# A change to a kernel

A Trainium2 kernel in raw Bass. Each change is traced through the code before it is run; then its result is given, and at the end why.

## The inputs

From the reference program:

~~~python
kernel_name = 'mk_decoder_preln_d1_seqx_r8_2b5367'
~~~

The reference program's inputs, by name, type and shape:

~~~text
x: float32 [16, 64, 512]
ctx_4096: float32 [16, 64, 512]
mask_1x1xSxS2_ff0: float32 [1, 1, 64, 64]
L0_xattn_Wq: float32 [4096, 512]
L0_xattn_Wk: float32 [1024, 512]
L0_xattn_Wv: float32 [1024, 512]
L0_xattn_Wo: float32 [512, 4096]
L0_xattn_q_norm_w: float32 [128]
L0_xattn_k_norm_w: float32 [128]
L0_ffn_gate_w: float32 [16, 512]
L0_ffn_bias: float32 [16]
L0_ffn_Wg: float32 [16, 256, 512]
L0_ffn_Wu: float32 [16, 256, 512]
L0_ffn_Wd: float32 [16, 512, 256]
L0_ffn_Sg: float32 [256, 512]
L0_ffn_Su: float32 [256, 512]
L0_ffn_Sd: float32 [512, 256]
~~~

## The kernel

This version passes the check below. Parts that the changes do not touch are left out, as marked.

~~~python
from contextlib import ExitStack
import concourse.bass as bass
from concourse import mybir
F32 = mybir.dt.float32
F16 = mybir.dt.float16
I32 = mybir.dt.int32
ALU = mybir.AluOpType
ACT = mybir.ActivationFunctionType
AX = mybir.AxisListType
P = 128
B, S, D = 16, 64, 512
T = B * S
NT = T // P
KC = D // P
H, G, HD = 32, 8, 128
HG = H // G
E, I = 16, 256
TOPK = 4
SHARED = E
IC = I // P
SW = 112
TS = 2 * SW
TILES = (T * TOPK + E * (TS - 1)) // TS
NS = 2 * TILES
NTK = NT * TOPK
# ... lines 26 to 29 left out
WS = 64.0
NEG = -1e30
HALF = D // 2
LG = 8
# ... lines 34 to 37 left out
def decoder_kernel(nc, x_half, ctx_t, mask, wq, wkv, wo, qk_norm, gate_t, bias, wgu, wd, h_rows, out):
    with ExitStack() as ctx:
        def sb(name, shape, dt=F32):
            return ctx.enter_context(nc.sbuf_tensor(name, shape, dt))
        def sem(name):
            return ctx.enter_context(nc.semaphore(name))
        ps = ctx.enter_context(nc.psum_tensor("ps", [P, 8, BANK], F32))
        ident = sb("ident", [P, P])
# ... lines 46 to 49 left out
        eps_q = sb("eps_q", [P, 1])
        mask_sb = sb("mask_sb", [P, S])
        norm_sb = sb("norm_sb", [P, 2])
        wqk = sb("wqk", [P, 1])
        gate_st = sb("gate_st", [P, KC, E])
        gate_hi = sb("gate_hi", [P, KC, E], F16)
        gate_lo = sb("gate_lo", [P, KC, E], F16)
# ... lines 57 to 75 left out
        reg_b = sb("reg_b", [P, 4096])
        reg_c = sb("reg_c", [P, 4096])
        xh = reg_x[:, :].rearrange("p (n l) -> p n l", n=B)
        hq = reg_h[:, :].rearrange("p (l n) -> p l n", n=B)
# ... lines 80 to 82 left out
        ctx_st = reg_c[:, :].rearrange("p (k t) -> p k t", k=KC)
# ... lines 84 to 116 left out
        rq = sb("rq", [P, 32])
# ... lines 118 to 122 left out
        wgu_st = [reg[:, 0:2048].rearrange("p (k n) -> p k n", k=KC) for reg in (reg_c, reg_x)]
        wd_st = [reg[:, 2048:3072].rearrange("p (k n) -> p k n", k=IC) for reg in (reg_c, reg_x)]
        wgu_hi, wgu_lo = (wq_hi, wo_hi), (wq_lo, wo_lo)
        wd_hi = [w.rearrange("p (k n) -> p k n", k=IC) for w in (flat(wkv_hi), reg_x[:, 3072:3584].bitcast(F16))]
        wd_lo = [w.rearrange("p (k n) -> p k n", k=IC) for w in (flat(wkv_lo), reg_x[:, 3584:4096].bitcast(F16))]
        z_hi = reg_a[:, 0:1024].bitcast(F16).rearrange("p (c t) -> p c t", c=IC)
        z_lo = reg_a[:, 1024:2048].bitcast(F16).rearrange("p (c t) -> p c t", c=IC)
# ... lines 130 to 136 stand in the diff
            return [region[:, col + i * words:col + (i + 1) * words].bitcast(dt) if dt != F32 else
                    region[:, col + i * words:col + (i + 1) * words] for i in range(2)]
        tz_hi = [w.rearrange("p (c s) -> p c s", c=IC) for w in pair(reg_b, 0, IC * TS, F16)]
        tz_lo = [w.rearrange("p (c s) -> p c s", c=IC) for w in pair(reg_b, IC * TS, IC * TS, F16)]
        tsilu, tz32 = (w.rearrange("p (c s) -> p c s", c=IC) for w in pair(reg_b, 2 * IC * TS, IC * TS))
# ... lines 142 to 148 left out
        sel = sb("sel", [P, NT, E], F16)
        wsum = sb("wsum", [P, NT])
        cw = sb("cw", [P, NT, E])
# ... lines 152 to 157 stand in the diff
        tok_no = sb("tok_no", [P, NT])
        dump_no = sb("dump_no", [P, NS])
        before = sb("before", [P, E, E])
        offs = sb("offs", [P, NT + 1, E])
# ... lines 162 to 174 left out
        need, is_eid, slot, slot_hi, slot_lo, slot_rest, slot_a, slot_b, dump, row_f = carve(
# ... lines 176 to 185 left out
        ctx_in, mask_in, small_in = sem("ctx_in"), sem("mask_in"), sem("small_in")
        wq_in, wkv_in, wo_in = sem("wq_in"), sem("wkv_in"), sem("wo_in")
        wgu_in = [sem(f"wgu_in{i}") for i in range(2)]
        wd_in = [sem(f"wd_in{i}") for i in range(2)]
        zeroed, consts, dve_consts = sem("zeroed"), sem("consts"), sem("dve_consts")
        chain = sem("chain")
        ctx_hi_done, ctx_split = sem("ctx_hi_done"), sem("ctx_split")
        stats1, swapped, var_ready, lnvar_ready, rstd_ready = (
            sem("stats1"), sem("swapped"), sem("var_ready"), sem("lnvar_ready"), sem("rstd_ready"))
        h1_done, x_plus_h = sem("h1_done"), sem("x_plus_h")
        qT1_ps, qT1_done = sem("qT1_ps"), sem("qT1_done")
        gram, s1_shift, e1_done, p1_done = sem("gram"), sem("s1_shift"), sem("e1_done"), sem("p1_done")
        diag_zero, diag_done, h2_done = sem("diag_zero"), sem("diag_done"), sem("h2_done")
        msg, x1_done, x1_moved = sem("msg"), sem("x1_done"), sem("x1_moved")
        h_done, hT_ps, hT_hi_done, hT_split = sem("h_done"), sem("hT_ps"), sem("hT_hi_done"), sem("hT_split")
        wq_hi_done, wq_split = sem("wq_hi_done"), sem("wq_split")
        wkv_hi_done, wkv_split = sem("wkv_hi_done"), sem("wkv_split")
        wo_hi_done, wo_split = sem("wo_hi_done"), sem("wo_split")
        s_ps, q_ps, k_ps, v_ps = sem("s_ps"), sem("q_ps"), sem("k_ps"), sem("v_ps")
        ssq_q_ps, ssq_k_ps, pT_ps, pv_ps, o_ps = (
            sem("ssq_q_ps"), sem("ssq_k_ps"), sem("pT_ps"), sem("pv_ps"), sem("o_ps"))
        q_hi_done, sq32_done, sq_hi_done, sq_split, q_split = (
            sem("q_hi_done"), sem("sq32_done"), sem("sq_hi_done"), sem("sq_split"), sem("q_split"))
        scaled, masked, max_done, shifted, exp_done = (
            sem("scaled"), sem("masked"), sem("max_done"), sem("shifted"), sem("exp_done"))
# ... lines 211 to 217 left out
        ln_q, rq_done, ln_k, rk_done, o_added = (
            sem("ln_q"), sem("rq_done"), sem("ln_k"), sem("rk_done"), sem("o_added"))
        gate_hi_done, gate_split, logits, sig_exp, cw_done = (
            sem("gate_hi_done"), sem("gate_split"), sem("logits"), sem("sig_exp"), sem("cw_done"))
        wgu_hi_done, wgu_split, wd_hi_done, wd_split = (
# ... lines 223 to 226 left out
        numbers, tables, h_stored, cw_stored = sem("numbers"), sem("tables"), sem("h_stored"), sem("cw_stored")
# ... lines 228 to 231 left out
        tT_ps, tT_hi_done, tT_split, cw_slot_done = sem("tT_ps"), sem("tT_hi_done"), sem("tT_split"), sem("cw_slot_done")
        tgu_ps, tsilu_done, tz32_done, tz_hi_done, tz_split = (
            sem("tgu_ps"), sem("tsilu_done"), sem("tz32_done"), sem("tz_hi_done"), sem("tz_split"))
        cw_cmp_done = sem("cw_cmp_done")
        td_ps, y_done = sem("td_ps"), sem("y_done")
        def loaded(r, par):
            return r * 8 + (8 if par else 16)
# ... lines 239 to 250 stand in the diff
        def _(sp):
# ... lines 252 to 257 stand in the diff
            x_pairs = xh.rearrange("p (t b) l -> p t b l", b=2)
            sp.wait_ge(x1_done, 8)
            for half in range(2):
                for b in range(2):
                    sp.dma_start(x_res[b * S:(b + 1) * S, :, half * HALF:(half + 1) * HALF],
                                 x_pairs[half * S:(half + 1) * S, :, b, :]).then_inc(x1_moved, 16)
            with sp.Fori(1, G) as g:
                sp.wait_ge(wq_split, g * KC)
                sp.dma_start(wq_st[:, :, :], wq[g]).then_inc(wq_in, 16)
# ... lines 267 to 278 left out
            def load_expert(n, par):
                e = sp.value_load(eid_int[0:1, bass.ds(n, 1)], min_val=0, max_val=E - 1)
                return (wgu[bass.ds(e, 1), :, :, :].rearrange("o p k n -> p (o k) n"),
                        wd[bass.ds(e, 1), :, :, :].rearrange("o p k n -> p (o k) n"))
            sp.wait_ge(eid_done, 1)
            for r in (1, 2):
                gu_src, d_src = load_expert(r - 1, r % 2)
                if r == 2:
                    sp.wait_ge(wgu_split, KC * (r - 1))
                sp.dma_start(wgu_st[r % 2], gu_src).then_inc(wgu_in[r % 2], 16)
                if r == 2:
                    sp.wait_ge(wd_split, IC * (r - 1))
                sp.dma_start(wd_st[r % 2], d_src).then_inc(wd_in[r % 2], 16)
            for t in range(NT):
                sp.wait_ge(d_added, t + 1)
# ... lines 294 to 307 stand in the diff
            pool.memset(ident[:, :], 0.0).then_inc(zeroed, 1)
            pool.memset(swap[:, :], 0.0).then_inc(zeroed, 1)
# ... lines 310 to 312 left out
            pool.memset(eps_q[:, :], 4096.0 * HD * EPS).then_inc(consts, 1)
# ... lines 314 to 410 left out
            def gather(r, par, copies):
                pool.tensor_copy(from_now[0:SW, par, :], from_row[0:SW, bass.ds((r - 1) * 2, 2)]).then_inc(now, 1)
                pool.wait_ge(now, copies)
                pool.nop(nofuse=True)
                for h in range(2):
                    pool.indirect_dma_start(h_slot[par][0:SW, h, :], None, h_rows, bass.IndirectOffsetOnAxis(
                        ap=from_now[0:SW, par, h:h + 1], axis=0)).then_inc(gathered[par], 16)
            def scatter(r, par, n, copies):
# ... lines 419 to 422 left out
                pool.tensor_copy(to_now[0:SW, par, :], to_row[0:SW, bass.ds((r - 1) * 2, 2)]).then_inc(now, 1)
# ... lines 424 to 426 left out
                pool.nop(nofuse=True)
                for h in range(2):
# ... lines 429 to 440 stand in the diff
                    scatter(r - 2, par, n - 2, ahead + r - 2)
                for c in range(IC):
                    pool.wait_ge(tz_hi_done, 2 * (r - 1) + c + 1)
                    pool.tensor_tensor(tz_lo[par][:, c, :], tz32[:, c, :], tz_hi[par][:, c, :],
# ... lines 445 to 451 stand in the diff
                scatter(r, r % 2, r, TILES + r)
# ... lines 453 to 459 stand in the diff
            act.dma_start(gate_st[:, :, :], gate_t.rearrange("p (k e) -> p k e", k=KC)).then_inc(small_in, 16)
            act.dma_start(bias_sb[:, :], bias).then_inc(small_in, 16)
            def ln_rstd(count, n):
                act.wait_ge(var_ready, count)
                act.activation(lnvar[:, n], lnvar[:, n], ACT.Ln, bias=eps_ln[:, :]).then_inc(lnvar_ready, 1)
# ... lines 465 to 487 stand in the diff
            def first_qT(t):
                act.wait_ge(qT1_ps, t + 1)
                act.activation(qT1[:, 4 * t:4 * t + 4, :], ps[:, 4 + t % 4, :].rearrange("p (j c) -> p j c", c=P),
                               ACT.Copy).then_inc(qT1_done, 1)
            def first_diag(b):
                act.wait_ge(p1_done, b + 1)
                act.wait_ge(diag_zero, 4)
                for k in range(4):
# ... lines 496 to 511 stand in the diff
                               ACT.Copy).then_inc(hT_hi_done, 1)
            def q_parts(p, u):
# ... lines 514 to 516 left out
                act.activation(q_hi[:, j // 2, 8 * th:8 * th + 8, j % 2, :],
                               bank.rearrange("p (b s) -> p b s", s=S), ACT.Copy).then_inc(q_hi_done, 1)
# ... lines 519 to 528 left out
            def probs_hi(i, t):
                act.wait_ge(pT_ps, ev(i, NT, t))
                act.activation(pT_hi[:, t, :], ps[:, 6 + t % 2, 0:256], ACT.Copy).then_inc(pT_hi_done, 1)
            def heads_hi(i, t):
                act.wait_ge(pv_ps, ev(i, NT, t))
                act.activation(o_hi[:, :, t, :, :].rearrange("p h b s -> p b h s"),
                               ps[:, 0:2, 0:256].rearrange("p b (h s) -> p b h s", s=S),
                               ACT.Copy).then_inc(o_hi_done, 1)
# ... lines 537 to 542 left out
            def k_scale(p, th):
                act.wait_ge(ssq_k_ps, ev(p, 2, th))
                act.activation(rk[:, th, :], ps[:, 4 + th, :], ACT.Ln, scale=1.0 / (16 * HD),
                               bias=eps_ln[:, :]).then_inc(ln_k, 1)
                act.wait_ge(ln_k, ev(p, 2, th))
                act.activation(rk[:, th, :], rk[:, th, :], ACT.Exp, scale=-0.5).then_inc(rk_done, 1)
            def k_hi_part(p, th):
                act.wait_ge(k_norm, ev(p, 2, th))
# ... lines 551 to 557 stand in the diff
                act.wait_ge(v_ps, ev(p, 2, th))
                act.activation(v_hi[:, 4 * th:4 * th + 4, :], ps[:, bank, :].rearrange("p (t d) -> p t d", d=HD),
                               ACT.Copy).then_inc(v_hi_done, 1)
            def expert_weights_hi(r, par, c):
                if c == 0:
                    act.wait_ge(wgu_in[par], loaded(r, par))
                act.activation(wgu_hi[par][:, c, :], wgu_st[par][:, c, :], ACT.Copy, scale=WS).then_inc(wgu_hi_done, 1)
# ... lines 565 to 568 left out
            def iteration(i, att, proj, split):
                p = i + 1
                for k in range(8):
# ... lines 572 to 575 left out
                    if att and (4 <= k if proj else k < 4):
                        if k % 4 == 0:
                            act.wait_ge(wo_in, 16 * i + 16)
                            if not proj:
# ... lines 580 to 597 stand in the diff
                    if split and t < KC:
                        if t == 0:
                            act.wait_ge(wq_in, 16 * (i + 3))
                        wq_chunk(t)
                    if att and proj and t in (3, 4):
# ... lines 603 to 615 left out
                if split:
                    act.wait_ge(wkv_in, 16 * (i + 3))
                    wkv_chunk(0)
                    wkv_chunk(1)
            def third_norm(t):
# ... lines 621 to 632 stand in the diff
            iteration(-1, False, True, True)
            with act.Fori(0, G - 2) as i:
                iteration(i, True, True, True)
            iteration(G - 2, True, True, False)
# ... lines 637 to 641 left out
            act.activation(score[:, :, :], ps[:, 7, 0:NT * E].rearrange("p (t e) -> p t e", e=E), ACT.Exp,
                           scale=-1.0 / WS).then_inc(sig_exp, 1)
# ... lines 644 to 667 left out
            def weighted(r, par, n, h):
# ... lines 669 to 673 left out
                act.activation(y[par][0:SW, h, :], ps[0:SW, 6 + h, :], ACT.Copy,
                               scale=cw_slot[0:SW, par, h:h + 1]).then_inc(y_done, 1)
            def step(r, par, n):
                more = n < TILES
# ... lines 678 to 705 left out
        def _(dve):
            steps = [0]
            def then(ins):
# ... lines 709 to 719 stand in the diff
                for n in range(B):
                    last = dve.bn_aggr(mv[:, n, :], bnst[:, n, :])
# ... lines 722 to 740 left out
            for n in range(B):
                dve.tensor_scalar(hq[:, :, n], xh[:, n, :], mean[:, n:n + 1], rstd[:, n:n + 1],
                                  ALU.subtract, ALU.mult).then_inc(h1_done, 1)
            def wq_lo_chunk(c):
                dve.scalar_tensor_tensor(wq_lo[:, c, :], wq_st[:, c, :], WS, wq_hi[:, c, :],
                                         ALU.mult, ALU.subtract).then_inc(wq_split, 1)
# ... lines 747 to 763 stand in the diff
                then(dve.tensor_tensor(blocks, ps[:, b, :].rearrange("p (j m) -> p j m", m=32),
                                       blockmask[:, :].unsqueeze(1).to_broadcast([P, 16, 32]), ALU.add))
                then(dve.tensor_reduce(smx[:, b, :], blocks, AX.X, ALU.max))
                dve.tensor_tensor(blocks, blocks, smx[:, b, :].unsqueeze(2).to_broadcast([P, 16, 32]),
                                  ALU.subtract).then_inc(s1_shift, 1)
            def first_probs(b):
                blocks = e1[:, b, :].rearrange("p (j m) -> p j m", m=32)
                dve.wait_ge(e1_done, b + 1)
                then(dve.tensor_reduce(ssum[:, b, :], blocks, AX.X, ALU.add))
# ... lines 773 to 783 stand in the diff
                dve.wait_ge(msg, u + 1)
                part = xl[:, 32 * u:32 * u + 32, :]
                last = dve.tensor_tensor(part, part, ps[:, (u + 4) % 8, :].rearrange("p (l n) -> p l n", n=B),
                                         ALU.add).then_inc(x1_done, 1)
            dve.wait_ge(x1_done, 8)
# ... lines 789 to 792 left out
            def transposed_lo(base, t, bank):
                dve.wait_ge(hT_hi_done, base + t + 1)
                dve.tensor_tensor(hT_lo[:, :, t * P:(t + 1) * P], ps[:, bank, :].rearrange("p (k c) -> p k c", c=P),
                                  hT_hi[:, :, t * P:(t + 1) * P], ALU.subtract).then_inc(hT_split, 1)
            def v_lo_part(p, th, bank):
# ... lines 798 to 814 stand in the diff
                dve.wait_ge(sq32_done, ev(p, 8, u))
                dve.tensor_tensor(q_lo[:, j // 2, 8 * th:8 * th + 8, j % 2, :],
                                  ps[:, 4 + u % 2, :].rearrange("p (b s) -> p b s", s=S),
                                  q_hi[:, j // 2, 8 * th:8 * th + 8, j % 2, :], ALU.subtract).then_inc(q_split, 1)
            def scale_scores(i, b):
                dve.wait_ge(s_ps, ev(i, 4, b))
                if b == 0:
                    dve.wait_ge(rq_done, i + 1)
                dve.tensor_tensor(prob[:, b, :].rearrange("p (g k) -> p g k", k=S),
                                  ps[:, b, :].rearrange("p (g k) -> p g k", k=S),
                                  rq[:, 8 * b:8 * b + 8].unsqueeze(2).to_broadcast([P, 8, S]),
                                  ALU.mult).then_inc(scaled, 1)
            def row_max(i, b):
                dve.wait_ge(masked, ev(i, 4, b))
                dve.tensor_reduce(rowmax[:, b, :], prob[:, b, :].rearrange("p (g k) -> p g k", k=S),
                                  AX.X, ALU.max).then_inc(max_done, 1)
            def normalise(i, b):
                t = prob[:, b, :].rearrange("p (g k) -> p g k", k=S)
                dve.wait_ge(exp_done, ev(i, 4, b))
                dve.tensor_reduce(rowsum[:, b, :], t, AX.X, ALU.add).then_inc(sum_done, 1)
                dve.wait_ge(sum_done, ev(i, 4, b))
                dve.reciprocal(rowinv[:, b, :], rowsum[:, b, :]).then_inc(inv_done, 1)
                dve.wait_ge(inv_done, ev(i, 4, b))
                dve.tensor_tensor(t, t, rowinv[:, b, :].unsqueeze(2).to_broadcast([P, 8, S]),
                                  ALU.mult).then_inc(prob_done, 1)
            def probs_lo(i, t):
                dve.wait_ge(pT_hi_done, ev(i, NT, t))
                dve.tensor_tensor(pT_lo[:, t, :], ps[:, 6 + t % 2, 0:256], pT_hi[:, t, :],
                                  ALU.subtract).then_inc(pT_split, 1)
            def heads_lo(i, t):
                dve.wait_ge(o_hi_done, ev(i, NT, t))
                dve.tensor_tensor(o_lo[:, :, t, :, :].rearrange("p h b s -> p b h s"),
                                  ps[:, 0:2, 0:256].rearrange("p b (h s) -> p b h s", s=S),
                                  o_hi[:, :, t, :, :].rearrange("p h b s -> p b h s"),
                                  ALU.subtract).then_inc(o_split, 1)
# ... lines 850 to 877 left out
            def third_norm(t):
                dve.wait_ge(rstd_ready, 3 + t)
                dve.tensor_scalar(h_tok[:, t, :], x_res[:, t, :], mv[:, t, 0:1], rstd[:, t:t + 1],
                                  ALU.subtract, ALU.mult).then_inc(h_done, 1)
            def wo_lo_chunk(i, c):
                dve.wait_ge(wo_hi_done, ev(i, HG, c))
                dve.scalar_tensor_tensor(wo_lo[:, c, :], wo_st[:, c, :], WS, wo_hi[:, c, :],
                                         ALU.mult, ALU.subtract).then_inc(wo_split, 1)
            def iteration(i, att, proj, split):
                p = i + 1
# ... lines 888 to 908 stand in the diff
                for t in range(NT if att or split else 0):
                    if att and t >= 1:
                        add_output(i, t - 1)
                        if not proj:
# ... lines 913 to 918 stand in the diff
                        dve.wait_ge(wq_hi_done, ev(i + 2, KC, t - 2))
                        wq_lo_chunk(t - 2)
                    if att and proj and t in (5, 6):
# ... lines 922 to 1015 left out
            then(dve.scalar_tensor_tensor(slot_rest[:, :], slot_hi[:, :], -float(HI8 * SW), slot[:, :],
                                          ALU.mult, ALU.add))
            then(dve.tensor_tensor(lo_cmp, slot_rest[:, :].unsqueeze(2).to_broadcast([P, NTK, HI8 - 1]),
                                   lo_steps[:, :].unsqueeze(1).to_broadcast([P, NTK, HI8 - 1]), ALU.is_ge))
            then(dve.tensor_reduce(slot_lo[:, :], lo_cmp, AX.X, ALU.add))
# ... lines 1021 to 1034 stand in the diff
                dve.scalar_tensor_tensor(x_res[:, t, :], ps[:, t % 4, :], 1.0 / WS, x_res[:, t, :],
                                         ALU.mult, ALU.add).then_inc(d_added, 1)
# ... lines 1037 to 1051 left out
            def slots_lo(r, par):
                for j in range(2):
                    dve.wait_ge(tT_hi_done, 2 * (r - 1) + j + 1)
                    dve.tensor_tensor(tT_lo[par][:, 2 * j:2 * j + 2, :],
                                      ps[:, 4 + j, 0:2 * TS].rearrange("p (k s) -> p k s", k=2),
                                      tT_hi[par][:, 2 * j:2 * j + 2, :], ALU.subtract).then_inc(tT_split, 1)
            def gated_up(r, n, c):
                dve.wait_ge(tsilu_done, 2 * (r - 1) + c + 1)
                if n >= 2:
# ... lines 1061 to 1079 stand in the diff
                if more:
                    expert_weights_lo(r + 1, 1 - par, 2)
                    expert_weights_lo(r + 1, 1 - par, 3)
                gated_up(r, n, 1)
# ... lines 1084 to 1092 stand in the diff
            def product(dst, terms, chunks):
                n = len(terms) * len(chunks)
# ... lines 1095 to 1103 left out
            pe.wait_ge(stats1, 1)
            pe.matmul(ps[:, 7, 0:2 * B], swap[:, :], mv[:, :, :].rearrange("p n s -> p (n s)"),
# ... lines 1106 to 1111 stand in the diff
                    for j in range(16):
                        for k in range(4):
                            l0 = LG * (16 * jh + j) + 2 * k
                            q2 = hq[rows, l0:l0 + 2, :].rearrange("p l n -> p (l n)")
# ... lines 1116 to 1129 stand in the diff
                if jh == 1:
                    pe.wait_ge(s1_shift, 4)
# ... lines 1132 to 1138 left out
            def transpose_rows(t):
                pe.wait_ge(h2_done, 2 * t + 2)
                if t >= 4:
                    pe.wait_ge(hT_split, t - 3)
                cols = ps[:, t % 4, :].rearrange("p (h k b c) -> p k b h c", h=2, k=2, b=2)
                for b in range(2):
                    for k in range(2):
                        last = pe.transpose(cols[:, k, b, :, :], h2[:, 2 * t + b, k * P:(k + 1) * P], ident[:, :])
                last.then_inc(hT_ps, 1)
# ... lines 1148 to 1154 left out
            def scores(i, b):
# ... lines 1156 to 1158 left out
                for t in range(2):
                    for m in range(2):
                        for r in range(2):
                            n = 2 * (2 * b + t) + r
                            col = ((t * 2 + m) * 2 + r) * S
# ... lines 1164 to 1190 left out
            def project_v(p, th, bank):
                for t in range(4 * th, 4 * th + 4):
                    rows = slice(t * P, (t + 1) * P)
                    last = product(ps[:, bank, (t % 4) * HD:(t % 4 + 1) * HD],
                                   parts(lambda c: ctx_hi[:, c, rows], lambda c: ctx_lo[:, c, rows],
                                         lambda c: wkv_hi[:, c, HD:2 * HD], lambda c: wkv_lo[:, c, HD:2 * HD]),
                                   range(KC))
                last.then_inc(v_ps, 1)
            def sum_q_squares(p):
                pe.wait_ge(sq_split, 8 * p + 8)
                for t in range(NT):
                    for m in range(2):
# ... lines 1203 to 1209 stand in the diff
            def sum_k_squares(p, th):
                pe.wait_ge(ksq_split, ev(p, 2, th))
                pe.matmul(ps[:, 4 + th, :], ones[:, :], ksq_hi[:, th, :], start=True, stop=False)
                pe.matmul(ps[:, 4 + th, :], ones[:, :], ksq_lo[:, th, :], start=False, stop=True).then_inc(ssq_k_ps, 1)
            def transpose_probs(i, t):
# ... lines 1215 to 1219 left out
                for m in range(2):
                    col = ((t % 2) * 2 + m) * P
# ... lines 1222 to 1235 left out
            def output(i, t):
# ... lines 1237 to 1241 left out
                product(ps[:, 2 + t % 2, :],
# ... lines 1243 to 1245 left out
                        range(HG)).then_inc(o_ps, 1)
            def iteration(i, att, proj, first=False):
                p = i + 1
                if att:
# ... lines 1250 to 1255 stand in the diff
                        if u < 2:
                            if att:
# ... lines 1258 to 1261 left out
                        project_q(p, u)
                    if att:
# ... lines 1264 to 1274 stand in the diff
                        sum_k_squares(p, 0)
                        sum_k_squares(p, 1)
                    heads_out(i, 0)
                    for t in range(NT):
# ... lines 1279 to 1282 left out
                        if proj and t >= 6:
                            pe.wait_ge(ln_k, ev(p, 2, t - 6))
# ... lines 1285 to 1305 stand in the diff
            with pe.Fori(1, G - 1) as i:
                iteration(i, True, True)
            iteration(G - 1, True, False)
            transpose_tokens(NT - 3, 4 + (NT - 3) % 2)
            transpose_tokens(NT - 2, 4 + (NT - 2) % 2)
            def shared_unit(u):
                if u == 0:
                    pe.wait_ge(wgu_split, KC)
# ... lines 1314 to 1400 left out
            def step(r, par, n):
                if n < TILES:
                    transpose_slots(r + 1, 1 - par, n + 1)
                if n == 1:
                    pe.wait_ge(d_added, NT)
                gate_up(r, par, n)
                if n >= 2:
                    down(r - 1, 1 - par, n - 1)
# ... lines 1409 to 1447 left out
~~~

## The check

Each version is built for the chip and then run in the instruction-level simulator with its race detector on. The run must end, and the outputs must be finite and agree with the reference within bounds. A version can fail by a data race, a semaphore race, a deadlock, NaN or inf, wrong values, a read of memory that it has not written, or a refusal by the build. The simulator fills memory that was never written with NaN and refuses most reads of bytes that still belong to an earlier tile.

## Change 1, to the kernel above

~~~diff
--- before.py
+++ after.py
@@ -130,7 +130,6 @@
         silu = reg_a[:, 2048:3072].rearrange("p (u n) -> p u n", u=2)
         z32 = reg_a[:, 3072:4096].rearrange("p (u n) -> p u n", u=2)
         on_b = reg_b[:, 0:NTK * SW // 2].bitcast(F16).rearrange("p (c s) -> p c s", s=SW)
-        on_a = reg_b[:, 2048:2048 + NTK * NS // 2].bitcast(F16).rearrange("p (c s) -> p c s", s=NS)
         on_tok = flat(wq_st)[:, 0:NTK * NS // 2].bitcast(F16).rearrange("p (c s) -> p c s", s=NS)
         def pair(region, col, n, dt=F32):
             words = n if dt == F32 else n // 2
@@ -152,6 +151,7 @@
         below = sb("below", [P, P], F16)
         row_no = sb("row_no", [P, 1])
         count_up = sb("count_up", [P, P])
+        count16 = sb("count16", [P, P], F16)
         tile_steps = sb("tile_steps", [P, NJT])
         hi_steps = sb("hi_steps", [P, HI8])
         lo_steps = sb("lo_steps", [P, HI8 - 1])
@@ -239,12 +239,13 @@
         def slots_read(r, par):
             return r * 16 + (16 if par else 0)
         def rounds(eng, step):
-            for r in range(1, 5):
+            first, last = 4, 4 + (TILES - 3 - 4) // 2 * 2
+            for r in range(1, first + 1):
                 step(r, r % 2, r)
-            with eng.Fori(2, TILES // 2 - 1) as m:
-                step(2 * m + 1, 1, 5)
-                step(2 * m + 2, 0, 6)
-            for r in (TILES - 1, TILES):
+            with eng.Fori(first // 2, last // 2) as m:
+                step(2 * m + 1, 1, first + 1)
+                step(2 * m + 2, 0, first + 2)
+            for r in range(last + 1, TILES + 1):
                 step(r, r % 2, r)
         block = ctx.enter_context(nc.Block())
         @block.sync
@@ -252,6 +253,7 @@
             xh_d = x_half.rearrange("p (n l) -> p n l", n=B)
             for j in range(4):
                 sp.dma_start(xh[:, 4 * j:4 * j + 4, :], xh_d[:, 4 * j:4 * j + 4, :]).then_inc(x_in[j], 16)
+            sp.dma_start(ctx_st, ctx_t.rearrange("p (k t) -> p k t", k=KC)).then_inc(ctx_in, 16)
             sp.dma_start(wq_st[:, :, :], wq[0]).then_inc(wq_in, 16)
             sp.dma_start(wkv_st[:, :, :], wkv[0]).then_inc(wkv_in, 16)
             sp.dma_start(wo_st[:, :, :], wo[0]).then_inc(wo_in, 16)
@@ -294,14 +296,17 @@
                 sp.dma_start(out[t * P:(t + 1) * P, :], x_res[:, t, :]).then_inc(stored, 16)
             for i in range(2):
                 sp.dma_start(out[T + i * SW:T + (i + 1) * SW, :], x_res[0:SW, i, :]).then_inc(stored, 16)
+            def load_round(r, par):
+                gu_src, d_src = load_expert(r - 1, par)
+                sp.wait_ge(wgu_split, (r - 1) * KC)
+                sp.dma_start(wgu_st[par], gu_src).then_inc(wgu_in[par], 16)
+                sp.wait_ge(wd_split, (r - 1) * IC)
+                sp.dma_start(wd_st[par], d_src).then_inc(wd_in[par], 16)
             with sp.Fori(1, TILES // 2) as m:
-                for par in (1, 0):
-                    r = 2 * m + (1 if par else 2)
-                    gu_src, d_src = load_expert(r - 1, par)
-                    sp.wait_ge(wgu_split, (r - 1) * KC)
-                    sp.dma_start(wgu_st[par], gu_src).then_inc(wgu_in[par], 16)
-                    sp.wait_ge(wd_split, (r - 1) * IC)
-                    sp.dma_start(wd_st[par], d_src).then_inc(wd_in[par], 16)
+                load_round(2 * m + 1, 1)
+                load_round(2 * m + 2, 0)
+            if TILES % 2:
+                load_round(TILES, 1)
             sp.wait_ge(scattered, 2 * 16 * TILES)
         @block.gpsimd
         def _(pool):
@@ -429,12 +434,12 @@
                     pool.indirect_dma_start(out, bass.IndirectOffsetOnAxis(ap=to_now[0:SW, par, h:h + 1], axis=0),
                                             y[par][0:SW, h, :], None, compute_op=ALU.add).then_inc(scattered, 16)
             def step(r, par, n):
-                ahead = r + 2
-                if n <= TILES - 2:
-                    pool.wait_ge(tT_ps, 2 * r)
-                    pool.wait_ge(cw_cmp_done, r)
+                ahead = r + 3
+                if n <= TILES - 3:
+                    pool.wait_ge(tT_ps, 2 * r + 2)
+                    pool.wait_ge(cw_cmp_done, r + 1)
                     pool.nop(nofuse=True)
-                    gather(ahead, par, ahead + (r - 3 if n >= 3 else 0))
+                    gather(ahead, 1 - par, ahead + (r - 3 if n >= 3 else 0))
                 else:
                     ahead = TILES
                 if n >= 3:
@@ -445,7 +450,10 @@
                                        ALU.subtract).then_inc(tz_split, 1)
             pool.wait_ge(rows_done, 1)
             pool.wait_ge(h_stored, 32)
-            for r in (1, 2):
+            for r in (1, 2, 3):
+                if r == 3:
+                    pool.wait_ge(tT_ps, 2)
+                    pool.wait_ge(cw_cmp_done, 1)
                 gather(r, r % 2, r)
             rounds(pool, step)
             for r in (TILES - 1, TILES):
@@ -453,7 +461,6 @@
         @block.scalar
         def _(act):
             act.preload_act_table_set("natural_log_exp_and_others")
-            act.dma_start(ctx_st, ctx_t.rearrange("p (k t) -> p k t", k=KC)).then_inc(ctx_in, 16)
             act.dma_start(mask_sb[0:S, :], mask).then_inc(mask_in, 16)
             act.dma_start(mask_sb[S:P, :], mask).then_inc(mask_in, 16)
             act.dma_start(norm_sb[:, :], qk_norm).then_inc(small_in, 16)
@@ -465,23 +472,15 @@
                 act.wait_ge(lnvar_ready, count)
                 act.activation(rstd[:, n], lnvar[:, n], ACT.Exp, scale=-0.5).then_inc(rstd_ready, 1)
             act.wait_ge(consts, 14)
+            ln_rstd(1, slice(0, B))
             act.wait_ge(ctx_in, 16)
             for c in range(KC):
                 act.activation(ctx_hi[:, c, :], ctx_st[:, c, :], ACT.Copy).then_inc(ctx_hi_done, 1)
-            ln_rstd(1, slice(0, B))
             def wq_chunk(c, first=False):
                 act.activation(wq_hi[:, c, :], wq_st[:, c, :], ACT.Copy, scale=WS).then_inc(wq_hi_done, 1)
             def wkv_chunk(c):
                 act.activation(wkv_hi[:, 2 * c:2 * c + 2, :], wkv_st[:, 2 * c:2 * c + 2, :], ACT.Copy,
                                scale=WS).then_inc(wkv_hi_done, 1)
-            act.wait_ge(wq_in, 16)
-            for c in range(KC):
-                wq_chunk(c)
-            act.wait_ge(wkv_in, 16)
-            for c in range(2):
-                wkv_chunk(c)
-            act.wait_ge(small_in, 48)
-            act.activation(gate_hi[:, :, :], gate_st[:, :, :], ACT.Copy, scale=WS).then_inc(gate_hi_done, 1)
             def first_exp(b):
                 act.wait_ge(s1_shift, b + 1)
                 act.activation(e1[:, b, :], e1[:, b, :], ACT.Exp, scale=float(S) ** -0.5).then_inc(e1_done, 1)
@@ -496,16 +495,21 @@
                     rows = slice(32 * k, 32 * k + 32)
                     act.activation(p1_diag[b][rows, :, rows], p1T[rows, b, :].rearrange("p (j m) -> p j m", m=32),
                                    ACT.Copy).then_inc(diag_done, 1)
-            for b in range(3):
+            for t in range(8):
+                first_qT(t)
+            first_exp(0)
+            for b in range(1, 4):
                 first_exp(b)
-            for t in range(4):
-                first_qT(t)
-            first_exp(3)
-            first_diag(0)
-            for t in range(4, 8):
-                first_qT(t)
-            for b in range(1, 4):
-                first_diag(b)
+                first_diag(b - 1)
+            act.wait_ge(wq_in, 16)
+            for c in range(KC):
+                wq_chunk(c)
+            act.wait_ge(wkv_in, 16)
+            for c in range(2):
+                wkv_chunk(c)
+            act.wait_ge(small_in, 48)
+            act.activation(gate_hi[:, :, :], gate_st[:, :, :], ACT.Copy, scale=WS).then_inc(gate_hi_done, 1)
+            first_diag(3)
             def transposed_hi(base, t, bank):
                 act.wait_ge(hT_ps, base + t + 1)
                 act.activation(hT_hi[:, :, t * P:(t + 1) * P], ps[:, bank, :].rearrange("p (k c) -> p k c", c=P),
@@ -551,7 +555,7 @@
                 act.activation(k_hi[:, th * BANK:(th + 1) * BANK], k32[:, th, :], ACT.Copy).then_inc(k_hi_done, 1)
             def q_rms(p):
                 act.wait_ge(ssq_q_ps, p + 1)
-                act.activation(rq[:, :], ps[:, 6, 0:32], ACT.Ln, scale=WS * WS / 16, bias=eps_q[:, :]).then_inc(ln_q, 1)
+                act.activation(rq[:, :], ps[:, 3, 0:32], ACT.Ln, scale=WS * WS / 16, bias=eps_q[:, :]).then_inc(ln_q, 1)
                 act.wait_ge(ln_q, p + 1)
                 act.activation(rq[:, :], rq[:, :], ACT.Exp, scale=-0.5).then_inc(rq_done, 1)
             def v_hi_part(p, th, bank):
@@ -580,18 +584,22 @@
                                 act.wait_ge(s_ps, ev(i, 4, 3))
                         act.activation(wo_hi[:, k % 4, :], wo_st[:, k % 4, :], ACT.Copy,
                                        scale=WS).then_inc(wo_hi_done, 1)
+                    if att and not proj and k == 2:
+                        probs_hi(i, 0)
+                        probs_hi(i, 1)
+                    if att and not proj and k == 4:
+                        heads_hi(i, 0)
                 if att and proj:
                     k_parts(p, 0)
                     k_parts(p, 1)
                 if proj:
                     q_rms(p)
-                if att:
+                if att and proj:
                     probs_hi(i, 0)
                     probs_hi(i, 1)
-                    if proj:
-                        k_scale(p, 0)
-                        k_scale(p, 1)
                     heads_hi(i, 0)
+                    k_scale(p, 0)
+                    k_scale(p, 1)
                 for t in range(NT if att or split else 0):
                     if att and t + 2 < NT:
                         probs_hi(i, t + 2)
@@ -621,12 +629,16 @@
                 ln_rstd(3 + t, slice(t, t + 1))
             k_parts(0, 0)
             k_parts(0, 1)
+            ln_rstd(2, slice(0, B))
             v_hi_part(0, 0, 6)
+            for t in range(2):
+                transposed_hi(0, t, t % 4)
             v_hi_part(0, 1, 7)
-            ln_rstd(2, slice(0, B))
             k_scale(0, 0)
+            for t in range(2, 5):
+                transposed_hi(0, t, t % 4)
             k_scale(0, 1)
-            for t in range(NT):
+            for t in range(5, NT):
                 transposed_hi(0, t, t % 4)
             k_hi_part(0, 0)
             k_hi_part(0, 1)
@@ -709,11 +721,6 @@
                 steps[0] += 1
                 ins.then_inc(chain, 1)
                 dve.wait_ge(chain, steps[0])
-            dve.wait_ge(numbers, 7)
-            dve.tensor_scalar(below[:, :], count_up[:, :], row_no[:, 0:1], None, ALU.is_gt)
-            dve.tensor_tensor(before[:, :, :], count_up[:, 0:E].unsqueeze(1).to_broadcast([P, E, E]),
-                              count_up[:, 0:E].unsqueeze(2).to_broadcast([P, E, E]), ALU.is_lt)
-            then(dve.memset(offs[:, 0, :], 0.0))
             def half_rows(n):
                 return dve.bn_stats(bnst[:, n, :], xh[:, n, :])
             def joined():
@@ -747,17 +754,6 @@
             def wkv_lo_chunk(c):
                 dve.scalar_tensor_tensor(wkv_lo[:, 2 * c:2 * c + 2, :], wkv_st[:, 2 * c:2 * c + 2, :], WS,
                                          wkv_hi[:, 2 * c:2 * c + 2, :], ALU.mult, ALU.subtract).then_inc(wkv_split, 1)
-            for c in range(KC):
-                dve.wait_ge(wq_hi_done, c + 1)
-                wq_lo_chunk(c)
-            for c in range(2):
-                dve.wait_ge(wkv_hi_done, c + 1)
-                wkv_lo_chunk(c)
-            dve.wait_ge(gate_hi_done, 1)
-            dve.scalar_tensor_tensor(gate_lo[:, :, :], gate_st[:, :, :], WS, gate_hi[:, :, :],
-                                     ALU.mult, ALU.subtract).then_inc(gate_split, 1)
-            dve.wait_ge(small_in, 48)
-            dve.tensor_tensor(wqk[:, :], norm_sb[:, 0:1], norm_sb[:, 1:2], ALU.mult).then_inc(dve_consts, 1)
             def first_shift(b):
                 dve.wait_ge(gram, b + 1)
                 blocks = e1[:, b, :].rearrange("p (j m) -> p j m", m=32)
@@ -773,11 +769,28 @@
                 then(dve.reciprocal(sinv[:, b, :], ssum[:, b, :]))
                 then(dve.tensor_tensor(blocks, blocks, sinv[:, b, :].unsqueeze(2).to_broadcast([P, 16, 32]), ALU.mult))
                 dve.transpose(p1T[:, b, :], e1[:, b, :]).then_inc(p1_done, 1)
+            dve.wait_ge(numbers, 7)
+            dve.tensor_copy(count16[:, :], count_up[:, :])
+            dve.tensor_scalar(below[:, :], count_up[:, :], row_no[:, 0:1], None, ALU.is_gt)
+            dve.tensor_tensor(before[:, :, :], count_up[:, 0:E].unsqueeze(1).to_broadcast([P, E, E]),
+                              count_up[:, 0:E].unsqueeze(2).to_broadcast([P, E, E]), ALU.is_lt)
+            then(dve.memset(offs[:, 0, :], 0.0))
             first_shift(0)
             for b in range(1, 4):
                 first_shift(b)
                 first_probs(b - 1)
             first_probs(3)
+            for c in range(KC):
+                dve.wait_ge(wq_hi_done, c + 1)
+                wq_lo_chunk(c)
+            for c in range(2):
+                dve.wait_ge(wkv_hi_done, c + 1)
+                wkv_lo_chunk(c)
+            dve.wait_ge(gate_hi_done, 1)
+            dve.scalar_tensor_tensor(gate_lo[:, :, :], gate_st[:, :, :], WS, gate_hi[:, :, :],
+                                     ALU.mult, ALU.subtract).then_inc(gate_split, 1)
+            dve.wait_ge(small_in, 48)
+            dve.tensor_tensor(wqk[:, :], norm_sb[:, 0:1], norm_sb[:, 1:2], ALU.mult).then_inc(dve_consts, 1)
             dve.wait_ge(x_plus_h, 4)
             xl = xh.rearrange("p n l -> p l n")
             for u in range(8):
@@ -798,17 +811,15 @@
                 dve.wait_ge(v_hi_done, ev(p, 2, th))
                 dve.tensor_tensor(v_lo[:, 4 * th:4 * th + 4, :], ps[:, bank, :].rearrange("p (t d) -> p t d", d=HD),
                                   v_hi[:, 4 * th:4 * th + 4, :], ALU.subtract).then_inc(v_split, 1)
-            v_lo_part(0, 0, 6)
-            v_lo_part(0, 1, 7)
             row_scales(2, 0)
             dve.wait_ge(rstd_ready, 2)
             for n in range(B):
                 dve.tensor_scalar(h2[:, n, :], xh[:, n, :], mean[:, n:n + 1], rstd[:, n:n + 1],
                                   ALU.subtract, ALU.mult).then_inc(h2_done, 1)
-                if n % 2 == 1 and n >= 5:
-                    transposed_lo(0, n // 2 - 2, (n // 2 - 2) % 4)
-            for t in range(NT - 2, NT):
+            for t in range(NT):
                 transposed_lo(0, t, t % 4)
+            v_lo_part(0, 0, 6)
+            v_lo_part(0, 1, 7)
             def q_lo_part(p, u):
                 j, th = u // 2, u % 2
                 dve.wait_ge(q_hi_done, ev(p, 8, u))
@@ -888,21 +899,34 @@
                 if att and proj:
                     for b in range(4):
                         scale_scores(i, b)
-                for k in range(8):
-                    if att and proj and k < 2:
+                for k in range(8 if proj else 0):
+                    if att and k < 2:
                         row_max(i, 2 * k)
                         row_max(i, 2 * k + 1)
-                    if att and not proj and k < 4:
-                        scale_scores(i, k)
-                    if att and not proj and 1 <= k < 5:
-                        row_max(i, k - 1)
-                    if proj:
-                        q_lo_part(p, k)
+                    q_lo_part(p, k)
                     if att and 2 <= k < 6:
                         normalise(i, k - 2)
                     if att and k >= 4:
                         wo_lo_chunk(i, k - 4)
-                if att:
+                if not proj:
+                    scale_scores(i, 0)
+                    scale_scores(i, 1)
+                    row_max(i, 0)
+                    scale_scores(i, 2)
+                    row_max(i, 1)
+                    wo_lo_chunk(i, 0)
+                    normalise(i, 0)
+                    scale_scores(i, 3)
+                    row_max(i, 2)
+                    probs_lo(i, 0)
+                    probs_lo(i, 1)
+                    normalise(i, 1)
+                    for c in range(1, HG):
+                        wo_lo_chunk(i, c)
+                    row_max(i, 3)
+                    heads_lo(i, 0)
+                    normalise(i, 2)
+                elif att:
                     probs_lo(i, 0)
                     probs_lo(i, 1)
                     heads_lo(i, 0)
@@ -913,6 +937,8 @@
                             third_stats(t - 1)
                     if att and t + 2 < NT:
                         probs_lo(i, t + 2)
+                    if not proj and t == 0:
+                        normalise(i, 3)
                     if att and proj and t in (1, 2):
                         key_norm(p, t - 1)
                     if split and 2 <= t < 2 + KC:
@@ -1021,14 +1047,11 @@
             dve.scalar_tensor_tensor(slot_a[:, :], slot_hi[:, :], float(HI8), slot_lo[:, :], ALU.mult, ALU.add)
             then(dve.scalar_tensor_tensor(slot_b[:, :], slot_lo[:, :], -float(SW), slot_rest[:, :], ALU.mult, ALU.add))
             shared_z(2)
-            dve.tensor_tensor(on_a, slot_a[:, :].unsqueeze(2).to_broadcast([P, NTK, NS]),
-                              count_up[:, 0:NS].unsqueeze(1).to_broadcast([P, NTK, NS]), ALU.is_equal)
-            then(dve.tensor_tensor(on_b, slot_b[:, :].unsqueeze(2).to_broadcast([P, NTK, SW]),
-                                   count_up[:, 0:SW].unsqueeze(1).to_broadcast([P, NTK, SW]), ALU.is_equal))
             shared_z(3)
-            for t in range(NT):
-                ks = slice(t * TOPK, (t + 1) * TOPK)
-                last = dve.tensor_scalar(on_tok[:, ks, :], on_a[:, ks, :], tok_no[:, t:t + 1], None, ALU.mult)
+            for c in range(NTK):
+                dve.tensor_scalar(on_tok[:, c, :], count16[:, 0:NS], slot_a[:, c:c + 1], tok_no[:, c // TOPK:c // TOPK + 1],
+                                  ALU.is_equal, ALU.mult)
+                last = dve.tensor_scalar(on_b[:, c, :], count16[:, 0:SW], slot_b[:, c:c + 1], None, ALU.is_equal)
             last.then_inc(onehots, 1)
             def shared_add(t):
                 dve.wait_ge(d_ps, t + 1)
@@ -1061,19 +1084,21 @@
                     dve.wait_ge(tz_split, 2 * (r - 2) + c + 1)
                 dve.scalar_tensor_tensor(tz32[:, c, :], ps[:, c, 256:256 + TS], 1.0 / WS, tsilu[:, c, :],
                                          ALU.mult, ALU.mult).then_inc(tz32_done, 1)
-            def slot_weights(r, par, n):
-                if n >= 3:
-                    dve.wait_ge(y_done, 2 * (r - 2))
+            def slot_weights(r, par):
                 dve.wait_ge(gathered[par], slots_read(r, par))
                 dve.tensor_tensor(cw_cmp[0:SW, par, :, :], h_slot[par][0:SW, :, D:HROW],
                                   is_eid[0:SW, bass.ds(r - 1, 1), :].to_broadcast([SW, 2, E]),
                                   ALU.mult).then_inc(cw_cmp_done, 1)
+            def slot_weights_sum(r, par, n):
                 dve.wait_ge(cw_cmp_done, r)
+                if n >= 3:
+                    dve.wait_ge(y_done, 2 * (r - 2))
                 dve.tensor_reduce(cw_slot[0:SW, par, :], cw_cmp[0:SW, par, :, :], AX.X, ALU.add).then_inc(cw_slot_done, 1)
             def step(r, par, n):
                 more = n < TILES
                 if more:
                     slots_lo(r + 1, 1 - par)
+                    slot_weights(r + 1, 1 - par)
                     expert_weights_lo(r + 1, 1 - par, 0)
                     expert_weights_lo(r + 1, 1 - par, 1)
                 gated_up(r, n, 0)
@@ -1084,9 +1109,10 @@
                 for c in range(IC):
                     down_weights_lo(r, par, c)
                 if more:
-                    slot_weights(r + 1, 1 - par, n + 1)
+                    slot_weights_sum(r + 1, 1 - par, n + 1)
             slots_lo(1, 1)
-            slot_weights(1, 1, 1)
+            slot_weights(1, 1)
+            slot_weights_sum(1, 1, 1)
             rounds(dve, step)
         @block.tensor
         def _(pe):
@@ -1106,6 +1132,14 @@
                       start=True, stop=True).then_inc(swapped, 1)
             pe.wait_ge(h1_done, B)
             pe.wait_ge(var_ready, 1)
+            for t in range(8):
+                if t >= 4:
+                    pe.wait_ge(qT1_done, t - 3)
+                for j in range(4):
+                    l0 = LG * (4 * t + j)
+                    last = pe.transpose(ps[:, 4 + t % 4, j * P:(j + 1) * P],
+                                        hq[:, l0:l0 + LG, :].rearrange("p l n -> p (l n)"), ident[:, :])
+                last.then_inc(qT1_ps, 1)
             for jh in range(2):
                 for half in range(2):
                     rows = slice(half * S, half * S + S)
@@ -1116,14 +1150,6 @@
                             last = pe.matmul(ps[32 * k:32 * k + 32, 2 * jh + half, 32 * j:32 * j + 32], q2, q2,
                                              start=True, stop=True)
                     last.then_inc(gram, 1)
-            for t in range(8):
-                if t >= 4:
-                    pe.wait_ge(qT1_done, t - 3)
-                for j in range(4):
-                    l0 = LG * (4 * t + j)
-                    last = pe.transpose(ps[:, 4 + t % 4, j * P:(j + 1) * P],
-                                        hq[:, l0:l0 + LG, :].rearrange("p l n -> p (l n)"), ident[:, :])
-                last.then_inc(qT1_ps, 1)
             pe.wait_ge(qT1_done, 8)
             for jh in range(2):
                 pe.wait_ge(diag_done, 8 * jh + 8)
@@ -1203,7 +1229,7 @@
                         for r in range(2):
                             col = (t * 2 + m) * 2 + r
                             for n, part in enumerate((sq_hi, sq_lo)):
-                                last = pe.matmul(ps[:, 6, col:col + 1],
+                                last = pe.matmul(ps[:, 3, col:col + 1],
                                                  part[:, m, 2 * t + r, :, :].rearrange("p h s -> p (h s)"),
                                                  ones[:, 0:1], start=(n == 0), stop=(n == 1))
                 last.then_inc(ssq_q_ps, 1)
@@ -1250,6 +1276,8 @@
                     for b in range(4):
                         if not first and b >= 2:
                             pe.wait_ge(o_added, i * NT + (b - 3))
+                        if first and b == 3:
+                            pe.wait_ge(ln_q, 1)
                         scores(i, b)
                 if proj:
                     for u in range(8):
@@ -1264,11 +1292,11 @@
                         for th in range(2):
                             pe.wait_ge(q_split, ev(p, 8, 6 + th))
                             project_k(p, th)
+                        pe.wait_ge(scaled, 4 * i + 4)
                     else:
                         pe.wait_ge(v_split, 2)
                     sum_q_squares(p)
                 if att:
-                    pe.wait_ge(ln_q, G if not proj else p + 1)
                     transpose_probs(i, 0)
                     transpose_probs(i, 1)
                     if proj:
@@ -1285,21 +1313,24 @@
                             project_v(p, t - 6, t - 2)
                         if not proj and t >= 3:
                             transpose_tokens(t - 3, 4 + (t - 3) % 2)
+                        if proj and t == 1:
+                            pe.wait_ge(ln_q, p + 1)
                         output(i, t)
             pe.wait_ge(ctx_split, KC)
             for th in range(2):
                 pe.wait_ge(x1_done, th + 1)
                 project_k(0, th)
-            for th in range(2):
-                pe.wait_ge(x1_done, th + 3)
-                project_v(0, th, 6 + th)
             pe.wait_ge(stats1, 2)
             pe.matmul(ps[:, 0, 0:2 * B], swap[:, :], mv[:, :, :].rearrange("p n s -> p (n s)"),
                       start=True, stop=True).then_inc(swapped, 1)
+            for th in range(2):
+                project_v(0, th, 6 + th)
+            pe.wait_ge(var_ready, 2)
+            transpose_rows(0)
+            transpose_rows(1)
             sum_k_squares(0, 0)
             sum_k_squares(0, 1)
-            pe.wait_ge(var_ready, 2)
-            for t in range(NT):
+            for t in range(2, NT):
                 transpose_rows(t)
             iteration(-1, False, True)
             iteration(0, True, True, first=True)
~~~

### Trace

1. The hunks in order:
- `on_a` goes and `count16` (SBUF, 256 bytes a partition) comes.
- `rounds` splits its loop differently, and sp's expert loads become `load_round`.
- The ctx load moves from the act queue to sp (`ctx_in`, `reg_c`).
- Pool gathers three rounds ahead into `1 - par` (`now`, `gathered`, `tT_ps`, `cw_cmp_done`).
- ACT: `ln_rstd(1)` goes before `ctx_hi`, `first_qT` goes first, and the weight splits go later. q_rms reads bank 3. The last iteration is interleaved, and the layer-2 start is reordered.
- DVE: constants and weight splits move, `transposed_lo` comes before `v_lo_part`, the last iteration is reordered, one-hots are made per column, and `slot_weights` is split in two.
- PE: qT transposes come before gram, project_v comes after the second swap matmul, `sum_q_squares` goes to bank 3, and the `ln_q` waits move.

2. Rounds. TILES = (4096 + 3568)//224 = 34 and NS = 68. The old `Fori(2, 16)` followed by rounds 33, 34 only tiles if the end is exclusive: m = 2..15, r = 5..32. New: first = 4, last = 4 + 27//2*2 = 30, and `Fori(2, 15)` gives r = 5..30, then 31..34 with n = r. sp's loop gives r = 3..34, and TILES is even, so the tail is skipped. All rounds are covered once.

3. Gather counts on `now`. Before step r there are r+2 gathers and, for r >= 3, r-3 scatters. The gather in step r makes r+3 = `ahead`, and its wait is `ahead + r - 3`. Step 5: 8 gathers + 2 scatters = 10 = 8+2. The scatter after it waits 8+3 = 11, correct. Step 31 gathers 34, since n <= 31. Steps 32..34 use ahead = 34: step 34 waits 34+32, matching scatter 32. The final ones wait 34+33 and 34+34. The index for 34 is columns 66:68 of 68.

4. Does gather r+3 overwrite a live slot? It goes to `1 - par`, the buffer of round r+1. Its readers are PE's transposes and DVE's cw_cmp product. `pool.wait_ge(tT_ps, 2 * r + 2)` and `cw_cmp_done >= r + 1` cover both. Two increments a round agree with `2 * (r - 1) + j + 1` on `tT_hi_done`. For gather 3 the waits are 2 and 1. Those readers have passed their `gathered[par]` waits (round 1: 32) before the next 32 increments start, so the semaphore is not ambiguous, and `from_now` is also free.

5. Does this make a cycle? Pool step r now waits for round r+1's transposes before making tz_lo of round r. PE does `transpose_slots(r + 1, ...)` first in step r, before `gate_up(r)`. DVE does `slots_lo` and `slot_weights(r+1)` before `gated_up(r)`. The end of DVE step r-1 needs y of r-2, hence tz of r-2, which is pool step r-2. The gather of r+1 was issued in step r-2. The dependencies run backwards in r, so no cycle appears in the printed lines. ACT's step is left out.

6. `cw_cmp[par]` is written for r+1 before the y_done wait that formerly preceded it. Its former reader is the reduce of r-1, on DVE. The Trainium skill's TensorE page names VectorE's queue as strict FIFO. After that reduce DVE issued product r and then waited `cw_cmp_done >= r`, so a later instruction had completed. The overwrite is ordered. The reduce into `cw_slot` still waits `y_done >= 2*(r+1-2)`, which covers weighted(r-1).

7. First attention. The swap result in bank 7 is read before `var_ready` 1, on which PE waits. qT uses banks 4..7 with `qT1_done >= t-3`; gram uses 0..3. ACT does qT 0..7, exp0, exp1, diag0, exp2, diag1, exp3, diag2, splits, diag3. DVE does shift0, shift1, probs0, shift2, probs1, shift3, probs2, probs3, then the lo splits. exp1 needs s1_shift 2; diag0 needs probs0, which needs exp0; exp2 needs shift2. Each is available. The messages need diag_done 8 and 16, and ACT reaches diag3 waiting only for loads. `numbers` 7 still precedes the first read of `blockmask` in first_shift.

8. `ln_rstd(1)` before `ctx_hi`: could DVE wait for ctx_hi before giving var_ready? The deciding lines 722 to 740 are left out. The printed second use, `row_scales(2, 0)` and then a separate wait on `rstd_ready`, suggests work may sit between, which would be safe. This cannot be settled here. The ctx DMA on sp still adds 16 to `ctx_in`.

9. Layer-2 start. project_v lost its x1_done waits on banks 6, 7. It now follows `stats1` 2, which DVE gives after `dve.wait_ge(x1_done, 8)`, so all banks were read. Bank 0 holds the swap until `var_ready` 2, waited before `transpose_rows(0)`. ACT's v_hi 0, hi 0, 1, v_hi 1, k_scale 0, hi 2..4 need v_ps, rows 0, 1, ssq_k, then rows up to 4. Row 4 needs hT_split 1, from DVE's lo(0) after hi(0). No cycle. v_lo last on DVE makes `v_split` 2 imply that all hT reads are finished.

10. Is bank 3 free for `sum_q_squares`? At p = 0 it was last read by transposed_lo(7), covered by `v_split` 2. In iteration i it held scores b = 3, read by scale_scores; `pe.wait_ge(scaled, 4 * i + 4)` covers it, and makes overwriting `rq` safe too. The next writers of bank 3 are output t = 1, after `ln_q >= p + 1`, and in iteration 0 scores b = 3, after `ln_q >= 1`. ln_q counts one per p, so p+1 is exact. Later scores b = 3 wait `o_added >= i*NT`, the last output.

11. The removed `ln_q` before transpose_probs guarded bank 6, which no longer holds sums. In iteration 0 banks 6, 7 held v, covered by `v_split` 2. project_k waits for q_split of u = 6, 7, whose banks are 4, 5, and later v uses `t - 2` = 4, 5. So 6, 7 hold only transposed probs, whose lo parts feed the previous heads.

12. Last iteration. DVE: scale0, scale1, max0, scale2, max1, wo_lo0, norm0, scale3, max2, probs_lo 0, 1, norm1, wo_lo1..3, max3, heads_lo0, norm2. probs_hi at ACT's k = 2 needs exp0 before it. max3 after wo_lo3 needs that exp3 not precede wo_hi at k = 3. The exp placement is in left-out lines 572 to 575. DVE formerly needed exp0 at its k = 2 and had max3 at k = 4. exp(k-1) at step k fits both: exp0..exp3 at k = 1..4, and heads_hi(0) at k = 4 follows. The old scale and max order against norm0 and norm1 is kept, so pool's masking and shifting meet the same sequence. norm3 at t = 0 precedes the transposes of t = 6. wo_hi at k = 0 still waits for all four scores.

13. In the other iterations k_scale moves after heads_hi(0). PE gives ssq_k before heads_out(0), and key_norm at t = 1, 2 comes later. This closes.

14. One-hots. `count16` is written before `then(...)`. Values to 127 and token numbers to 1023 are exact in fp16. slot_a precedes slot_b in the FIFO, whose `then` waits. The pointer scalars have equal dtype as far as printed. on_b takes 1792 words, on_tok 1088. The inc on the final on_b covers earlier writes in the queue, as the Trainium skill's VectorE FIFO statement supports.

15. Forecast: no fault follows from the printed lines. The riskiest new access is `sum_q_squares` into bank 3, closed by `pe.wait_ge(scaled, 4 * i + 4)` and the `ln_q` waits. What remains open is a possible deadlock in the left-out order of ctx_lo and exp. A pass is expected.

Verdict before the run: it passes the check (chance of passing: 82 in 100).

### Result

The version passed the check.

## Why change 1 passed

A near version failed with a data race:

~~~text
PsumBankConflict: PSUM bank conflict (core 0): PE WRITE(ps) and the earlier Activation READ(ps) both use PSUM bank 3, partitions 0-31, and nothing orders them: the earlier instruction is Activation instruction #95 and engine PE is only synchronized with Activation instructions through #94.
Prior Instruction I-954 : ACT Activation wait:S[ssq_q_ps]>=1 out=[dt.float32@rq_set:[[32, 128], [1, 32]]] in=[dt.float32@ps_set+1536:[[4096, 128], [1, 32]], dt.float32@eps_q_set:[[1, 128], [1, 1]], 256, 0] func=ActivationFunctionType.Ln  update:S[ln_q]++1
[cut]
~~~

From that version to this one:

~~~diff
--- before.py
+++ after.py
@@ -1085,12 +1085,13 @@
                 dve.scalar_tensor_tensor(tz32[:, c, :], ps[:, c, 256:256 + TS], 1.0 / WS, tsilu[:, c, :],
                                          ALU.mult, ALU.mult).then_inc(tz32_done, 1)
-            def slot_weights(r, par, n):
-                if n >= 3:
-                    dve.wait_ge(y_done, 2 * (r - 2))
+            def slot_weights(r, par):
                 dve.wait_ge(gathered[par], slots_read(r, par))
                 dve.tensor_tensor(cw_cmp[0:SW, par, :, :], h_slot[par][0:SW, :, D:HROW],
                                   is_eid[0:SW, bass.ds(r - 1, 1), :].to_broadcast([SW, 2, E]),
                                   ALU.mult).then_inc(cw_cmp_done, 1)
+            def slot_weights_sum(r, par, n):
                 dve.wait_ge(cw_cmp_done, r)
+                if n >= 3:
+                    dve.wait_ge(y_done, 2 * (r - 2))
                 dve.tensor_reduce(cw_slot[0:SW, par, :], cw_cmp[0:SW, par, :, :], AX.X, ALU.add).then_inc(cw_slot_done, 1)
             def step(r, par, n):
@@ -1098,5 +1099,5 @@
                 if more:
                     slots_lo(r + 1, 1 - par)
-                    slot_weights(r + 1, 1 - par, n + 1)
+                    slot_weights(r + 1, 1 - par)
                     expert_weights_lo(r + 1, 1 - par, 0)
                     expert_weights_lo(r + 1, 1 - par, 1)
@@ -1108,6 +1109,9 @@
                 for c in range(IC):
                     down_weights_lo(r, par, c)
+                if more:
+                    slot_weights_sum(r + 1, 1 - par, n + 1)
             slots_lo(1, 1)
-            slot_weights(1, 1, 1)
+            slot_weights(1, 1)
+            slot_weights_sum(1, 1, 1)
             rounds(dve, step)
         @block.tensor
@@ -1273,4 +1277,6 @@
                         if not first and b >= 2:
                             pe.wait_ge(o_added, i * NT + (b - 3))
+                        if first and b == 3:
+                            pe.wait_ge(ln_q, 1)
                         scores(i, b)
                 if proj:
~~~

The riskiest move is `sum_q_squares` from `ps[:, 6, ...]` to `ps[:, 3, ...]`, because scores b = 3 and odd outputs also write bank 3. In the kernel before the change, the sums lay in bank 6 and `pe.wait_ge(ln_q, G if not proj else p + 1)` preceded the first transposed probabilities.

Now `iteration(-1, False, True)` leaves the p = 0 sums in bank 3, and ACT's `q_rms(0)` reads them there. Iteration 0 has no `o_added` wait for its scores, so `if first and b == 3: pe.wait_ge(ln_q, 1)` is what orders them after that read. The near version lacks exactly this line. Its message names I-954, the Ln that waits `S[ssq_q_ps]>=1` and updates `S[ln_q]`, as the unordered reader of bank 3. The PE instruction is not named. The added wait stands directly before the b = 3 scores of iteration 0, whose results `scale_scores` reads from bank 3, and those are the first PE writes to that bank after the p = 0 sums. The other lines that differ, those of `slot_weights`, touch no PSUM.

From iteration 0 on, `pe.wait_ge(scaled, 4 * i + 4)` protects the scores from the sums, and `pe.wait_ge(ln_q, p + 1)` at t = 1 protects the sums from the output. The deciding rule comes from the message and agrees with the Trainium skill's PSUM page: two engines may not use one bank and quadrant unordered.

On a chip. No chip run of this version is shown, and a pass in the simulator leaves that open.

The trace in hindsight. The forecast was right, and step 10 decided it: it lists the writers of bank 3 and closes scores b = 3 of iteration 0 with `ln_q >= 1`, the wait missing from the near version. Recounted: TILES 34, NS 68, loop rounds 5 to 30, the `now` waits 10 and 11 in step 5, one-hot words 1792 and 1088. 

Step 8 left open whether DVE gives `var_ready` only after the ctx split; the result rules out a deadlock there. Steps 5 and 12 rested on left-out ACT lines, step 12 with a guessed placement, "exp0..exp3 at k = 1..4". The pass shows no deadlock but does not confirm that placement. Step 9 relied on unprinted lines for the place where `stats1` reaches 2.

To carry over. When scratch results move to another PSUM bank, list every next writer of that bank, including the first iteration where the usual wait is skipped, and find the wait on the scratch reader's completion before each one.
